# Wide-and-deep recommendation forward pass with gathered and one-hot embedding lookups

A Trainium2 kernel in raw Bass, and a series of changes to it. Each change is traced through the code, then its result is given.

Four large tables and two cross tables are read by indirect DMA from the GpSimd queue, while four small tables are looked up by one-hot matmuls, in two passes ("pairs") of 1024 samples each. For a pass, TensorE spreads each index over the partitions into PSUM, ScalarE copies it to `idx_bc`, VectorE builds `onehot`, and TensorE multiplies by the split tables into three rotating `look_ps` banks. The joined rows are transposed in `tr_ps` and split into high and low parts, and then go through two hidden layers that alternate between the two `mm_ps` banks (the last half step uses `tr_ps[0]`), block by block of 512 samples. The second pass is threaded through the block loop by slot tables. Every cross-engine order rests on explicit semaphore waits, mostly on running counts, such as `index_spread`, `index_copied`, `rows_summed` or `layer_high`.

## The inputs

The reference program's inputs, by name, type and shape:

~~~text
r_dense: float32 [2048, 13]
r_s0: int32 [2048]
r_s1: int32 [2048]
r_s2: int32 [2048]
r_s3: int32 [2048]
r_s4: int32 [2048]
r_s5: int32 [2048]
r_s6: int32 [2048]
r_s7: int32 [2048]
L0_rec_E0: float32 [125000, 64]
L0_rec_E1: float32 [25000, 64]
L0_rec_E2: float32 [12500, 64]
L0_rec_E3: float32 [375, 64]
L0_rec_E4: float32 [375, 64]
L0_rec_E5: float32 [1000, 64]
L0_rec_E6: float32 [500, 64]
L0_rec_E7: float32 [100, 64]
L0_rec_w0: float32 [125000, 1]
L0_rec_w1: float32 [25000, 1]
L0_rec_w2: float32 [12500, 1]
L0_rec_w3: float32 [375, 1]
L0_rec_w4: float32 [375, 1]
L0_rec_w5: float32 [1000, 1]
L0_rec_w6: float32 [500, 1]
L0_rec_w7: float32 [100, 1]
L0_rec_wc0: float32 [140625, 1]
L0_rec_wc1: float32 [500000, 1]
L0_rec_Wd_deep: float32 [13, 64]
L0_rec_Wd_wide: float32 [13, 1]
L0_rec_W1: float32 [576, 512]
L0_rec_W2: float32 [512, 256]
L0_rec_W3: float32 [256, 1]
L0_rec_bias: float32 [1, 1]
~~~

## The kernel

This version passes the check below.

~~~python
import numpy as np
import concourse.bass as bass
from concourse import mybir
from contextlib import ExitStack
P = 128
BATCH = 2048
D = 64
ND = 13
VOCABS = [125000, 25000, 12500, 375, 375, 1000, 500, 100]
H1, H2 = 512, 256
GATHERED = [0, 1, 2, 5]
LOOKED_UP = [3, 4, 6, 7]
FIELDS = GATHERED + LOOKED_UP
NG, NL, NF = len(GATHERED), len(LOOKED_UP), len(FIELDS)
ROW = D + 1
CROSSES = [(3, 4), (5, 6)]
NX = len(CROSSES)
SPLIT = 3
TILES = BATCH // P
BLOCK = 512
BT = BLOCK // P
BLOCKS = BATCH // BLOCK
PAIR = 2 * BLOCK
PT = 2 * BT
CHUNKS = [-(-VOCABS[f] // P) for f in LOOKED_UP]
CHUNK0 = [sum(CHUNKS[:i]) for i in range(NL)]
NCH = sum(CHUNKS)
GROUPS = [[0, 1], [2, 3]]
NGR = len(GROUPS)
UNITS = NGR * PT
BUILT = [c + n for c, n in zip(CHUNK0, CHUNKS)]
LOOK_BANKS = 3
SPREADS = NL * 2
KB = NF * D // P
TURN_ORDER = [2, 0, 3, 1]
M1, M2 = H1 // P, H2 // P
TURNS = M1 + M2
NROWS = SPLIT * SPLIT * ND
DFOLD = 8
WDENSE_AFTER, FIRST_TURN_AFTER = [10, 12], 12
MERGED = 10
WARM_UP = 8
SPREAD_SLOTS = [range(0, 3), range(3, 6), range(6, 8)]
ONEHOT_SLOTS = [range(0, 0), range(0, 3), range(3, 6), range(6, 8), range(8, 11)]
LOOK_SLOTS = [range(0, 0)] * 3 + [range(0, 3), range(3, 6), range(6, 9), range(9, 12), range(12, 14),
                                  range(14, 16)]
def slot(slots, n):
    return slots[n] if n < len(slots) else range(0)
def program(nc, index, dense_t, big, small, wc, wd_deep_t, wd_wide, w1, w2, w3, bias, out):
    f32, bf16, f16, i32 = mybir.dt.float32, mybir.dt.bfloat16, mybir.dt.float16, mybir.dt.int32
    f32r = mybir.dt.float32r
    ALU, ACT, AX = mybir.AluOpType, mybir.ActivationFunctionType, mybir.AxisListType
    dense_dram = nc.dram_tensor("dense_dram", (SPLIT, ND, BATCH), bf16, kind="Internal").ap()
    with ExitStack() as ctx:
        def sb(name, shape, dt):
            return ctx.enter_context(nc.sbuf_tensor(name, shape, dt))
        def pb(name, shape):
            return ctx.enter_context(nc.psum_tensor(name, shape, f32))
        def sem(name):
            return ctx.enter_context(nc.semaphore(name))
        idx_raw = sb("idx_raw", [P, NF, TILES], i32)
        idx_f = sb("idx_f", [P, NF + NX, TILES], f32)
        idx_wrap = sb("idx_wrap", [P, NF + NX, TILES], f32)
        idx_sum = sb("idx_sum", [P, NF + NX, TILES], f32)
        vocab = sb("vocab", [P, NF + NX, TILES], f32)
        vocab_last = sb("vocab_last", [P, NF + NX, TILES], f32)
        idx_gather = sb("idx_gather", [P, NG, TILES], i32)
        idx_cross = sb("idx_cross", [P, NX, TILES], i32)
        idx_look = sb("idx_look", [P, NL, TILES], f16)
        idx_bc = sb("idx_bc", [P, NL, PAIR], f16)
        zero = sb("zero", [P, P], f32)
        zero16 = sb("zero16", [P, BLOCK], bf16)
        ident = sb("ident", [P, P], f32)
        ident16 = sb("ident16", [P, P], f16)
        row_id = sb("row_id", [P, max(CHUNKS)], f32)
        table = sb("table", [P, NCH, ROW], f32)
        table_parts = sb("table_parts", [P, NCH, SPLIT, ROW], bf16)
        onehot = sb("onehot", [P, NCH, PAIR], bf16)
        dense_sb = sb("dense_sb", [ND * DFOLD, BATCH // DFOLD], f32)
        dense_parts = sb("dense_parts", [ND * DFOLD, SPLIT, BATCH // DFOLD], bf16)
        dense_stack = sb("dense_stack", [NROWS, BATCH], bf16)
        wd_sb = sb("wd_sb", [D, ND], f32)
        wd_rep = sb("wd_rep", [D, SPLIT * SPLIT, ND], f32)
        take_rest = sb("take_rest", [NROWS, SPLIT - 1], f32)
        w1d_sb = sb("w1d_sb", [D, H1], f32)
        wdense = sb("wdense", [NROWS, H1 + 1], f32)
        wdense_parts = sb("wdense_parts", [NROWS, SPLIT - 1, H1 + 1], bf16)
        wdense_stack = sb("wdense_stack", [NROWS, H1 + 1], bf16)
        w1_sb = sb("w1_sb", [P, KB, H1], f32)
        w1_hi = sb("w1_hi", [P, KB, H1], f32r)
        w1_lo = sb("w1_lo", [P, KB, H1], f32r)
        w2_sb = sb("w2_sb", [P, M1, H2], f32)
        w2_hi = sb("w2_hi", [P, M1, H2], f32r)
        w2_lo = sb("w2_lo", [P, M1, H2], f32r)
        w3_sb = sb("w3_sb", [P, M2], f32)
        bias_sb = sb("bias_sb", [P, 1], f32)
        x = sb("x", [P, TILES, NF * ROW], f32)
        xt_hi = [sb(f"xt_hi{h}", [P, KB, BLOCK], f32r) for h in range(2)]
        xt_lo = [sb(f"xt_lo{h}", [P, KB, BLOCK], f32r) for h in range(2)]
        h1_hi = sb("h1_hi", [P, M1, BLOCK], f32r)
        h1_lo = sb("h1_lo", [P, M1, BLOCK], f32r)
        h2 = sb("h2", [P, M2, BLOCK], f32)
        h2_first = sb("h2_first", [P, BLOCK], f32)
        h2_w3 = sb("h2_w3", [P, BLOCK], f32)
        ones = sb("ones", [P, 1], f32)
        wide = sb("wide", [P, TILES], f32)
        cross = sb("cross", [P, NX, TILES], f32)
        cross_sum = sb("cross_sum", [P, TILES], f32)
        wide_sum = sb("wide_sum", [P, TILES], f32)
        result = sb("result", [P, TILES], f32)
        look_ps = [pb(f"look_ps{k}", [P, BLOCK]) for k in range(LOOK_BANKS)]
        tr_ps = [pb(f"tr_ps{k}", [P, BLOCK]) for k in range(2)]
        mm_ps = [pb(f"mm_ps{k}", [P, BLOCK]) for k in range(2)]
        deep_ps = pb("deep_ps", [P, 2, TILES])
        index_loaded = sem("index_loaded")
        table_loaded = [sem(f"table_loaded{k}") for k in range(2)]
        dense_loaded = sem("dense_loaded")
        wd_loaded = sem("wd_loaded")
        wide_weight_loaded = sem("wide_weight_loaded")
        wd_replicated = sem("wd_replicated")
        take_rest_ready = sem("take_rest_ready")
        ones_ready = sem("ones_ready")
        w1_loaded = sem("w1_loaded")
        w2_loaded = sem("w2_loaded")
        w3_loaded = sem("w3_loaded")
        bias_loaded = sem("bias_loaded")
        zero_ready = sem("zero_ready")
        warm_up_ready = sem("warm_up_ready")
        ident_ready = sem("ident_ready")
        row_id_ready = sem("row_id_ready")
        vocab_ready = sem("vocab_ready")
        index_ready = sem("index_ready")
        index_spread = sem("index_spread")
        index_copied = sem("index_copied")
        wdense_done = sem("wdense_done")
        wdense_copied = sem("wdense_copied")
        table_a_rounded = sem("table_a_rounded")
        table_first_ready = sem("table_first_ready")
        table_rounded, table_rest, table_last = sem("table_rounded"), sem("table_rest"), sem("table_last")
        dense_rounded, dense_rest, dense_last = sem("dense_rounded"), sem("dense_rest"), sem("dense_last")
        wdense_rounded, wdense_rest, wdense_last = sem("wdense_rounded"), sem("wdense_rest"), sem("wdense_last")
        dense_stored = sem("dense_stored")
        dense_stacked = sem("dense_stacked")
        w1_high = sem("w1_high")
        w1_low = sem("w1_low")
        w2_high = sem("w2_high")
        w2_low = sem("w2_low")
        rows_gathered = [[sem(f"rows_gathered{b}_{k}") for k in range(NG // 2)] for b in range(BLOCKS)]
        cross_gathered = sem("cross_gathered")
        onehot_ready = sem("onehot_ready")
        looked_up = sem("looked_up")
        rows_copied = sem("rows_copied")
        rows_summed = sem("rows_summed")
        turned = sem("turned")
        turned_high = sem("turned_high")
        turned_low = sem("turned_low")
        layer_done = sem("layer_done")
        layer1_low = sem("layer1_low")
        layer_high = sem("layer_high")
        dense_wide_done = sem("dense_wide_done")
        h2_used = sem("h2_used")
        h2_summed = sem("h2_summed")
        deep_done = sem("deep_done")
        wide_ready = sem("wide_ready")
        vector_step = sem("vector_step")
        result_ready = sem("result_ready")
        result_stored = sem("result_stored")
        CA = CHUNK0[GROUPS[0][-1]] + CHUNKS[GROUPS[0][-1]]
        table_a, table_a_parts = table[:, 0:CA], [table_parts[:, 0:CA, i, :] for i in range(SPLIT)]
        table_b, table_b_parts = table[:, CA:], [table_parts[:, CA:, i, :] for i in range(SPLIT)]
        dense_in, dense_in_parts = dense_sb[:], [dense_parts[:, i, :] for i in range(SPLIT)]
        def unit(n):
            return n // PT, n % PT
        def halves(b, m):
            return (0, 1) if (b, m) == (BLOCKS - 1, M2 - 1) else (None,)
        def samples(half):
            return slice(0, BLOCK) if half is None else slice(half * BLOCK // 2, (half + 1) * BLOCK // 2)
        def result_bank(n, half=None):
            return tr_ps[0] if half == 1 else mm_ps[n % 2]
        def merged(pair, n):
            return pair == 0 and n < MERGED
        def written(pair, n):
            kind = merged(pair, n)
            count = sum(merged(p, i) == kind for p in range(pair + 1) for i in range(UNITS if p < pair else n + 1))
            return (rows_copied if kind else rows_summed), count
        def turns_after(b, m):
            return [(), (0,), (1,), (), (2,), (3,)][m] if b + 1 < BLOCKS else ()
        def spread_bank(pair, n):
            return (look_ps + tr_ps + mm_ps + tr_ps)[n] if pair == 0 else look_ps[n % LOOK_BANKS]
        block = ctx.enter_context(nc.Block())
        @block.sync
        def _(sp):
            sp.dma_start(idx_raw[:], index).then_inc(index_loaded, 16)
            sp.dma_start(table[:, 0:CA], small[:, 0:CA]).then_inc(table_loaded[0], 16)
            sp.dma_start(table[:, CA:], small[:, CA:]).then_inc(table_loaded[1], 16)
            sp.dma_start(wd_sb[:], wd_deep_t).then_inc(wd_loaded, 16)
            sp.dma_start(w1d_sb[:], w1[0:D, :]).then_inc(wd_loaded, 16)
            sp.dma_start(dense_sb[:], dense_t.rearrange("k (b n) -> (k b) n", b=DFOLD)).then_inc(dense_loaded, 16)
            sp.dma_start(w1_sb[:], w1[D:, :].rearrange("(k p) n -> p k n", p=P)).then_inc(w1_loaded, 16)
            sp.dma_start(w2_sb[:], w2.rearrange("(k p) n -> p k n", p=P)).then_inc(w2_loaded, 16)
            for r in range(0, NROWS, ND):
                sp.dma_start(wdense[r:r + ND, H1:H1 + 1], wd_wide).then_inc(wide_weight_loaded, 16)
            sp.dma_start(w3_sb[:], w3).then_inc(w3_loaded, 16)
            sp.dma_start(bias_sb[:], bias.to_broadcast([P, 1])).then_inc(bias_loaded, 16)
            sp.wait_ge(dense_last, 1)
            sp.dma_start(dense_dram.rearrange("s k (b n) -> (k b) s n", b=DFOLD), dense_parts[:])\
              .then_inc(dense_stored, 16)
            sp.wait_ge(dense_stored, 16)
            for b in range(SPLIT):
                r = b * SPLIT * ND
                sp.dma_start(dense_stack[r:r + SPLIT * ND, :], dense_dram.rearrange("s k n -> (s k) n"))\
                  .then_inc(dense_stacked, 16)
            sp.wait_ge(result_ready, 1)
            sp.dma_start(out, result[:]).then_inc(result_stored, 16)
            sp.wait_ge(result_stored, 16)
        @block.gpsimd
        def _(pool):
            nc.gpsimd.memset(zero[:], 0.0).then_inc(zero_ready, 1)
            nc.gpsimd.iota(row_id[:], pattern=[[P, max(CHUNKS)]], base=0, channel_multiplier=1,
                           allow_small_or_imprecise_dtypes=True).then_inc(row_id_ready, 1)
            pool.wait_ge(zero_ready, 1)
            for m in (ident16, ident):
                nc.gpsimd.affine_select(out=m[:], in_=zero[:], compare_op=ALU.not_equal, fill=1.0, base=0,
                                        pattern=[[-1, P]], channel_multiplier=1).then_inc(ident_ready, 1)
            nc.gpsimd.memset(ones[:], 1.0).then_inc(ones_ready, 1)
            pool.wait_ge(index_ready, 2)
            for b in range(BLOCKS):
                for pair in range(NG // 2):
                    for t in range(b * BT, (b + 1) * BT):
                        for g in (2 * pair, 2 * pair + 1):
                            nc.gpsimd.indirect_dma_start(
                                out=x[:, t, g * ROW:(g + 1) * ROW], out_offset=None, in_=big[g],
                                in_offset=bass.IndirectOffsetOnAxis(ap=idx_gather[:, g, t:t + 1], axis=0),
                            ).then_inc(rows_gathered[b][pair], 16)
            pool.wait_ge(index_ready, 3)
            for c in range(NX):
                for t in range(TILES):
                    nc.gpsimd.indirect_dma_start(
                        out=cross[:, c, t:t + 1], out_offset=None, in_=wc[c],
                        in_offset=bass.IndirectOffsetOnAxis(ap=idx_cross[:, c, t:t + 1], axis=0),
                    ).then_inc(cross_gathered, 16)
        @block.scalar
        def _(act):
            def copy_spread(pair, n):
                i, h = n // 2, n % 2
                act.wait_ge(index_spread, pair * SPREADS + n + 1)
                if pair and h == 0:
                    act.wait_ge(onehot_ready, BUILT[i])
                nc.scalar.copy(idx_bc[:, i, h * BLOCK:(h + 1) * BLOCK], spread_bank(pair, n)[:])\
                    .then_inc(index_copied, 1)
            def turned_hi(b, q):
                n = b * KB + q
                act.wait_ge(turned, n + 1)
                nc.scalar.copy(xt_hi[b % 2][:, TURN_ORDER[q], :], tr_ps[n % 2][:]).then_inc(turned_high, 1)
            def relu(n, dst, half=None):
                act.wait_ge(layer_done, n + 1 + (half == 1))
                s = samples(half)
                nc.scalar.activation(dst[:, s], result_bank(n, half)[:, s], ACT.Relu).then_inc(layer_high, 1)
            def weight_high(q):
                g = TURN_ORDER[q]
                nc.scalar.copy(w1_hi[:, g, :], w1_sb[:, g, :]).then_inc(w1_high, 1)
            def copy_rows(n):
                k, t = unit(n)
                lo, hi = (NG + GROUPS[k][0]) * ROW, (NG + GROUPS[k][-1] + 1) * ROW
                act.wait_ge(looked_up, n + 1)
                nc.scalar.copy(x[:, t, lo:hi], look_ps[n % LOOK_BANKS][:, 0:hi - lo]).then_inc(rows_copied, 1)
            act.wait_ge(table_loaded[0], 16)
            nc.scalar.copy(table_a_parts[0], table_a).then_inc(table_a_rounded, 1)
            for n in range(4):
                copy_spread(0, n)
            act.wait_ge(table_loaded[1], 16)
            nc.scalar.copy(table_b_parts[0], table_b).then_inc(table_rounded, 1)
            for n in range(4, SPREADS):
                copy_spread(0, n)
            act.wait_ge(wd_loaded, 32)
            nc.scalar.copy(wd_rep[:], wd_sb[:].unsqueeze(1).to_broadcast([D, SPLIT * SPLIT, ND]))\
                .then_inc(wd_replicated, 1)
            act.wait_ge(table_rest, 1)
            nc.scalar.copy(table_b_parts[1], table_b).then_inc(table_rounded, 1)
            copy_rows(0)
            copy_rows(1)
            act.wait_ge(dense_loaded, 16)
            nc.scalar.copy(dense_in_parts[0], dense_in).then_inc(dense_rounded, 1)
            act.wait_ge(w1_loaded, 16)
            weight_high(0)
            copy_rows(2)
            copy_rows(3)
            act.wait_ge(dense_rest, 1)
            nc.scalar.copy(dense_in_parts[1], dense_in).then_inc(dense_rounded, 1)
            copy_rows(4)
            copy_rows(5)
            weight_high(1)
            act.wait_ge(wdense_done, 1)
            nc.scalar.copy(wdense[:, 0:H1], mm_ps[1][0:NROWS, :]).then_inc(wdense_copied, 1)
            act.wait_ge(wdense_copied, 1)
            act.wait_ge(wide_weight_loaded, 16 * SPLIT * SPLIT)
            copy_rows(6)
            copy_rows(7)
            nc.scalar.copy(wdense_parts[:, 0, :], wdense[:]).then_inc(wdense_rounded, 1)
            for n in range(PT, MERGED):
                copy_rows(n)
            act.wait_ge(wdense_rest, 1)
            nc.scalar.copy(wdense_parts[:, 1, :], wdense[:]).then_inc(wdense_rounded, 1)
            turned_hi(0, 0)
            weight_high(2)
            turned_hi(0, 1)
            weight_high(3)
            turned_hi(0, 2)
            act.wait_ge(w2_loaded, 16)
            nc.scalar.copy(w2_hi[:], w2_sb[:]).then_inc(w2_high, 1)
            turned_hi(0, 3)
            for b in range(BLOCKS):
                for m in range(M1):
                    n = b * TURNS + m
                    relu(n, h1_hi[:, m, :])
                    for k in slot(SPREAD_SLOTS, n):
                        copy_spread(1, k)
                    for g in turns_after(b, m):
                        turned_hi(b + 1, g)
                for m in range(M2):
                    if b > 0:
                        act.wait_ge(h2_used, (b - 1) * M2 + m + 1)
                    for half in halves(b, m):
                        relu(b * TURNS + M1 + m, h2[:, m, :], half)
                    for g in turns_after(b, M1 + m):
                        turned_hi(b + 1, g)
        @block.vector
        def _(dve):
            steps = [0]
            def step(ins):
                steps[0] += 1
                ins.then_inc(vector_step, 1)
                dve.wait_ge(vector_step, steps[0])
            nc.vector.memset(zero16[:], 0.0).then_inc(warm_up_ready, 1)
            sizes = [VOCABS[f] for f in FIELDS] + [VOCABS[a] * VOCABS[b] for a, b in CROSSES]
            for k, v in enumerate(sizes):
                nc.vector.memset(vocab[:, k, :], float(v)).then_inc(vocab_ready, 1)
                nc.vector.memset(vocab_last[:, k, :], float(v - 1)).then_inc(vocab_ready, 1)
            dve.wait_ge(index_loaded, 16)
            step(nc.vector.tensor_copy(idx_f[:, 0:NF, :], idx_raw[:]))
            for c, (a, b) in enumerate(CROSSES):
                ins = nc.vector.scalar_tensor_tensor(
                    out=idx_f[:, NF + c, :], in0=idx_f[:, FIELDS.index(a), :], scalar=float(VOCABS[b]),
                    in1=idx_f[:, FIELDS.index(b), :], op0=ALU.mult, op1=ALU.add)
            step(ins)
            dve.wait_ge(vocab_ready, 2 * len(sizes))
            step(nc.vector.scalar_tensor_tensor(out=idx_wrap[:], in0=idx_f[:], scalar=0.0, in1=vocab[:],
                                                op0=ALU.is_lt, op1=ALU.mult))
            step(nc.vector.tensor_tensor(idx_sum[:], idx_wrap[:], idx_f[:], ALU.add))
            for dst, lo, hi in ((idx_look, NG, NF), (idx_gather, 0, NG), (idx_cross, NF, NF + NX)):
                nc.vector.scalar_tensor_tensor(out=dst[:], in0=idx_sum[:, lo:hi], scalar=0.0,
                                               in1=vocab_last[:, lo:hi], op0=ALU.max, op1=ALU.min)\
                    .then_inc(index_ready, 1)
            def build_onehot(pair, chunks):
                for c in chunks:
                    i = max(k for k in range(NL) if CHUNK0[k] <= c)
                    if c == CHUNK0[i]:
                        dve.wait_ge(index_copied, pair * SPREADS + 2 * i + 2)
                    nc.vector.tensor_scalar(
                        onehot[:, c, :], idx_bc[:, i, :], row_id[:, c - CHUNK0[i]:c - CHUNK0[i] + 1],
                        None, ALU.is_equal).then_inc(onehot_ready, 1)
            def weight_low(dst, src, hi, ready, count, done):
                dve.wait_ge(ready, count)
                nc.vector.tensor_tensor(dst, src, hi.bitcast(f32), ALU.subtract).then_inc(done, 1)
            def w1_low_part(q):
                g = TURN_ORDER[q]
                weight_low(w1_lo[:, g, :], w1_sb[:, g, :], w1_hi[:, g, :], w1_high, q + 1, w1_low)
            def sum_parts(pair, n):
                k, t = unit(n)
                group = GROUPS[k]
                dve.wait_ge(looked_up, pair * UNITS + n + 1)
                nc.vector.tensor_reduce(
                    x[:, pair * PT + t, (NG + group[0]) * ROW:(NG + group[-1] + 1) * ROW]
                    .rearrange("p (f n) -> p f n", n=ROW),
                    look_ps[n % LOOK_BANKS][:, 0:len(group) * SPLIT * ROW]
                    .rearrange("p (f c n) -> p f n c", c=SPLIT, n=ROW), AX.X, ALU.add,
                ).then_inc(rows_summed, 1)
            def turned_lo(b, q):
                n, g = b * KB + q, TURN_ORDER[q]
                dve.wait_ge(turned_high, n + 1)
                nc.vector.tensor_tensor(xt_lo[b % 2][:, g, :], tr_ps[n % 2][:], xt_hi[b % 2][:, g, :].bitcast(f32),
                                        ALU.subtract).then_inc(turned_low, 1)
            def relu_lo(b, m):
                n = b * TURNS + m
                dve.wait_ge(layer_high, n + 1)
                nc.vector.scalar_tensor_tensor(out=h1_lo[:, m, :], in0=mm_ps[n % 2][:], scalar=0.0,
                                               in1=h1_hi[:, m, :].bitcast(f32), op0=ALU.max,
                                               op1=ALU.subtract).then_inc(layer1_low, 1)
            def beside(n):
                build, sums = list(slot(ONEHOT_SLOTS, n)), list(slot(LOOK_SLOTS, n))
                for k in range(max(len(build), len(sums))):
                    for q in sums[k:k + 1]:
                        sum_parts(1, q)
                    build_onehot(1, build[k:k + 1])
            def weigh(b):
                if b == 0:
                    dve.wait_ge(w3_loaded, 16)
                dve.wait_ge(layer_high, b * TURNS + M1 + 1)
                nc.vector.tensor_scalar(h2_first[:], h2[:, 0, :], w3_sb[:, 0:1], None, ALU.mult).then_inc(h2_used, 1)
                dve.wait_ge(h2_used, b * M2 + 1)
                if b > 0:
                    dve.wait_ge(deep_done, b)
                for half in halves(b, 1):
                    dve.wait_ge(layer_high, b * TURNS + M1 + 2 + (half == 1))
                    s = samples(half)
                    nc.vector.scalar_tensor_tensor(out=h2_w3[:, s], in0=h2[:, 1, s], scalar=w3_sb[:, 1:2],
                                                   in1=h2_first[:, s], op0=ALU.mult, op1=ALU.add)\
                        .then_inc(h2_used, 1)
            dve.wait_ge(table_a_rounded, 1)
            step(nc.vector.tensor_tensor(table_a, table_a, table_a_parts[0], ALU.subtract))
            step(nc.vector.tensor_copy(table_a_parts[1], table_a))
            nc.vector.tensor_tensor(table_a_parts[2], table_a, table_a_parts[1], ALU.subtract)\
                .then_inc(table_first_ready, 1)
            dve.wait_ge(row_id_ready, 1)
            build_onehot(0, range(0, CA))
            dve.wait_ge(table_rounded, 1)
            nc.vector.tensor_tensor(table_b, table_b, table_b_parts[0], ALU.subtract).then_inc(table_rest, 1)
            build_onehot(0, range(CA, NCH))
            for part in range(1, SPLIT):
                nc.vector.tensor_scalar(take_rest[:, part - 1:part], row_id[0:NROWS, 0:1], float(part * SPLIT * ND), -1.0,
                                        ALU.is_ge, ALU.mult).then_inc(take_rest_ready, 1)
            dve.wait_ge(table_rounded, 2)
            dve.wait_ge(table_rest, 1)
            nc.vector.tensor_tensor(table_b_parts[2], table_b, table_b_parts[1], ALU.subtract).then_inc(table_last, 1)
            dve.wait_ge(dense_rounded, 1)
            nc.vector.tensor_tensor(dense_in, dense_in, dense_in_parts[0], ALU.subtract).then_inc(dense_rest, 1)
            w1_low_part(0)
            dve.wait_ge(dense_rounded, 2)
            dve.wait_ge(dense_rest, 1)
            nc.vector.tensor_tensor(dense_in_parts[2], dense_in, dense_in_parts[1], ALU.subtract).then_inc(dense_last, 1)
            w1_low_part(1)
            for n in range(MERGED, UNITS):
                sum_parts(0, n)
                if n == WDENSE_AFTER[0]:
                    dve.wait_ge(wdense_rounded, 1)
                    dve.wait_ge(take_rest_ready, SPLIT - 1)
                    nc.vector.scalar_tensor_tensor(out=wdense[:], in0=wdense_parts[:, 0, :],
                                                   scalar=take_rest[:, 0:1], in1=wdense[:],
                                                   op0=ALU.mult, op1=ALU.add).then_inc(wdense_rest, 1)
                if n == WDENSE_AFTER[1]:
                    dve.wait_ge(wdense_rounded, 2)
                    dve.wait_ge(wdense_rest, 1)
                    nc.vector.scalar_tensor_tensor(out=wdense_stack[:], in0=wdense_parts[:, 1, :],
                                                   scalar=take_rest[:, 1:2], in1=wdense[:],
                                                   op0=ALU.mult, op1=ALU.add).then_inc(wdense_last, 1)
                if n == FIRST_TURN_AFTER + 1:
                    turned_lo(0, 0)
            turned_lo(0, 1)
            w1_low_part(2)
            turned_lo(0, 2)
            w1_low_part(3)
            turned_lo(0, 3)
            for b in range(BLOCKS):
                for m in range(M1):
                    n = b * TURNS + m
                    relu_lo(b, m)
                    if n == 0:
                        weight_low(w2_lo[:], w2_sb[:], w2_hi[:], w2_high, 1, w2_low)
                    beside(n)
                    if m == 0 and b > 0:
                        weigh(b - 1)
                    for g in turns_after(b, m):
                        turned_lo(b + 1, g)
                for m in range(M2):
                    beside(b * TURNS + M1 + m)
                    for g in turns_after(b, M1 + m):
                        turned_lo(b + 1, g)
            for b in range(BLOCKS):
                for k in range(NG // 2):
                    dve.wait_ge(rows_gathered[b][k], 16 * 2 * BT)
            for pair, n in ((0, MERGED - 1), (1, UNITS - 1)):
                dve.wait_ge(*written(pair, n))
            nc.vector.tensor_reduce(
                wide[:], x[:].rearrange("p t (g n) -> p t g n", n=2 * ROW)[:, :, :, 0:2 * ROW:2 * ROW - 1],
                AX.XY, ALU.add).then_inc(wide_ready, 1)
            dve.wait_ge(wide_ready, 1)
            dve.wait_ge(dense_wide_done, 1)
            step(nc.vector.tensor_tensor(wide[:], wide[:], deep_ps[:, 1, :], ALU.add))
            dve.wait_ge(cross_gathered, 16 * NX * TILES)
            step(nc.vector.tensor_tensor(cross_sum[:], cross[:, 0, :], cross[:, 1, :], ALU.add))
            dve.wait_ge(bias_loaded, 16)
            step(nc.vector.scalar_tensor_tensor(out=wide_sum[:], in0=cross_sum[:], scalar=bias_sb[:, 0:1],
                                                in1=wide[:], op0=ALU.add, op1=ALU.add))
            weigh(BLOCKS - 1)
            dve.wait_ge(deep_done, BLOCKS + 1)
            nc.vector.tensor_tensor(result[:], wide_sum[:], deep_ps[:, 0, :], ALU.add).then_inc(result_ready, 1)
        @block.tensor
        def _(pe):
            def spread_index(pair, n):
                i, h = n // 2, n % 2
                bank = spread_bank(pair, n)
                if pair == 0:
                    before = [k for k in range(n) if spread_bank(0, k) is bank]
                    if before:
                        pe.wait_ge(index_copied, before[-1] + 1)
                elif n >= LOOK_BANKS:
                    pe.wait_ge(index_copied, pair * SPREADS + n - LOOK_BANKS + 1)
                else:
                    pe.wait_ge(*written(0, UNITS - LOOK_BANKS + n))
                for s in range(BT):
                    t = pair * PT + h * BT + s
                    last = nc.tensor.matmul(bank[:, s * P:(s + 1) * P],
                                            idx_look[:, i, t:t + 1].to_broadcast([P, P]), ident16[:],
                                            start=True, stop=True)
                last.then_inc(index_spread, 1)
            def look_up(pair, n):
                k, t = unit(n)
                if n == PT and pair == 0:
                    pe.wait_ge(table_last, 1)
                if n >= LOOK_BANKS:
                    pe.wait_ge(*written(pair, n - LOOK_BANKS))
                else:
                    pe.wait_ge(index_copied, n + 1 if pair == 0 else 2 * SPREADS)
                group = GROUPS[k]
                for i in group:
                    if t == 0:
                        pe.wait_ge(onehot_ready, pair * NCH + BUILT[i])
                    rows = table_parts[:, CHUNK0[i]:CHUNK0[i] + CHUNKS[i], :, :]
                    if merged(pair, n):
                        at = (i - group[0]) * ROW
                        passes = [(c, rows[:, c, p, :]) for c in range(CHUNKS[i]) for p in range(SPLIT)]
                    else:
                        at = (i - group[0]) * SPLIT * ROW
                        passes = [(c, rows[:, c, :, :].rearrange("p c n -> p (c n)")) for c in range(CHUNKS[i])]
                    for q, (c, part) in enumerate(passes):
                        last = nc.tensor.matmul(look_ps[n % LOOK_BANKS][:, at:at + part.shape[-1]],
                                                onehot[:, CHUNK0[i] + c, t * P:(t + 1) * P], part,
                                                start=q == 0, stop=q == len(passes) - 1)
                last.then_inc(looked_up, 1)
            def turn(b, q):
                n, g = b * KB + q, TURN_ORDER[q]
                if g < NG // 2:
                    pe.wait_ge(rows_gathered[b][g], 16 * 2 * BT)
                else:
                    pe.wait_ge(*written(b // 2, (g - NG // 2 + 1) * PT - 1))
                if n >= 2:
                    pe.wait_ge(turned_low, n - 1)
                else:
                    pe.wait_ge(index_copied, SPREADS)
                for s in range(BT):
                    last = nc.tensor.transpose(tr_ps[n % 2][:, s * P:(s + 1) * P],
                                               x[:, b * BT + s, 2 * g * ROW + 1:2 * g * ROW + 1 + 2 * D], ident[:])
                last.then_inc(turned, 1)
            def wait_bank(n):
                if n >= 2:
                    pe.wait_ge(layer_high, n - 1)
                    b, m = (n - 2) // TURNS, (n - 2) % TURNS
                    if m < M1:
                        pe.wait_ge(layer1_low, b * M1 + m + 1)
            def product(dst, w_hi, w_lo, a_hi, a_lo, start, stop):
                nc.tensor.matmul(dst, w_hi, a_hi, start=start, stop=False)
                nc.tensor.matmul(dst, w_hi, a_lo, start=False, stop=False)
                return nc.tensor.matmul(dst, w_lo, a_hi, start=False, stop=stop)
            def layer1(b, m, blocks=range(KB)):
                n = b * TURNS + m
                if 0 in blocks:
                    wait_bank(n)
                    nc.tensor.matmul(mm_ps[n % 2][:], wdense_stack[:, m * P:(m + 1) * P],
                                     dense_stack[:, b * BLOCK:(b + 1) * BLOCK], start=True, stop=False)
                c = slice(m * P, (m + 1) * P)
                for q in blocks:
                    g = TURN_ORDER[q]
                    if b == 0 and m == 0:
                        pe.wait_ge(w1_low, q + 1)
                    if m == 0:
                        pe.wait_ge(turned_low, b * KB + q + 1)
                    last = product(mm_ps[n % 2][:], w1_hi[:, g, c], w1_lo[:, g, c], xt_hi[b % 2][:, g, :],
                                   xt_lo[b % 2][:, g, :], False, q == KB - 1)
                if KB - 1 in blocks:
                    last.then_inc(layer_done, 1)
            def layer2(b, m, half=None):
                n = b * TURNS + M1 + m
                if half != 1:
                    wait_bank(n)
                c, s = slice(m * P, (m + 1) * P), samples(half)
                bank = result_bank(n, half)
                for k in range(M1):
                    if m == 0:
                        pe.wait_ge(layer1_low, b * M1 + k + 1)
                    last = product(bank[:, s], w2_hi[:, k, c], w2_lo[:, k, c], h1_hi[:, k, s],
                                   h1_lo[:, k, s], k == 0, k == M1 - 1)
                last.then_inc(layer_done, 1)
            def layer3(b, half=None):
                pe.wait_ge(h2_used, (b + 1) * M2 + (half == 1))
                if b == 0:
                    pe.wait_ge(ones_ready, 1)
                s = samples(half)
                for at in range(s.start, s.stop, P):
                    t = b * BT + at // P
                    last = nc.tensor.matmul(deep_ps[:, 0, t:t + 1], h2_w3[:, at:at + P], ones[:],
                                            start=True, stop=True)
                last.then_inc(deep_done, 1)
            pe.wait_ge(warm_up_ready, 1)
            for _ in range(WARM_UP):
                nc.tensor.matmul(mm_ps[1][:], zero16[:, 0:P], zero16[:], start=True, stop=True)
            pe.wait_ge(ident_ready, 2)
            pe.wait_ge(index_ready, 1)
            for n in range(SPREADS):
                spread_index(0, n)
            pe.wait_ge(table_first_ready, 1)
            for n in range(UNITS):
                look_up(0, n)
                if n == FIRST_TURN_AFTER:
                    turn(0, 0)
                if n == UNITS - 1:
                    turn(0, 1)
                if n == 1:
                    pe.wait_ge(wd_replicated, 1)
                    pe.wait_ge(index_copied, 7)
                    nc.tensor.matmul(mm_ps[1][0:NROWS, :], wd_rep[:].rearrange("p r k -> p (r k)"), w1d_sb[:],
                                     start=True, stop=True).then_inc(wdense_done, 1)
            pe.wait_ge(wdense_last, 1)
            pe.wait_ge(dense_stacked, 16 * SPLIT)
            layer1(0, 0, range(0, 2))
            turn(0, 2)
            layer1(0, 1, range(0, 2))
            for t in range(TILES):
                last = nc.tensor.matmul(deep_ps[:, 1, t:t + 1], dense_stack[:, t * P:(t + 1) * P],
                                        wdense_stack[:, H1:H1 + 1], start=True, stop=True)
            last.then_inc(dense_wide_done, 1)
            layer1(0, 0, range(2, 3))
            turn(0, 3)
            layer1(0, 1, range(2, 3))
            for b in range(BLOCKS):
                for m in range(M1):
                    n = b * TURNS + m
                    layer1(b, m, range(KB - 1, KB) if n < 2 else range(KB))
                    if m == 1 and b > 0:
                        layer3(b - 1)
                    for k in slot(SPREAD_SLOTS, n):
                        spread_index(1, k)
                    for k in slot(LOOK_SLOTS, n):
                        look_up(1, k)
                    for g in turns_after(b, m):
                        turn(b + 1, g)
                if b == 0:
                    pe.wait_ge(w2_low, 1)
                for m in range(M2):
                    for half in halves(b, m):
                        layer2(b, m, half)
                    for k in slot(LOOK_SLOTS, b * TURNS + M1 + m):
                        look_up(1, k)
                    for q in turns_after(b, M1 + m):
                        turn(b + 1, q)
            for half in range(2):
                layer3(BLOCKS - 1, half)
def kernel(**inputs):
    import concourse.bacc as bacc
    from concourse.bass_utils import run_bass_kernel_spmd
    a = {k: np.ascontiguousarray(v) for k, v in inputs.items()}
    table = {}
    for k, f in enumerate(FIELDS):
        row = [a[f"L0_rec_w{f}"], a[f"L0_rec_E{f}"]]
        table[f] = np.concatenate(row if k % 2 == 0 else row[::-1], axis=1)
    index = np.stack([a[f"r_s{f}"].reshape(TILES, P) for f in FIELDS])
    small = np.concatenate([np.pad(table[f], ((0, -VOCABS[f] % P), (0, 0))) for f in LOOKED_UP])
    w1 = a["L0_rec_W1"].reshape(1 + NF, D, H1)[[0] + [1 + f for f in FIELDS]].reshape(-1, H1)
    arrays = {
        "index": index.transpose(2, 0, 1),
        "dense_t": a["r_dense"].T,
        "small": small.reshape(NCH, P, ROW).transpose(1, 0, 2),
        "wd_deep_t": a["L0_rec_Wd_deep"].T,
        "wd_wide": a["L0_rec_Wd_wide"],
        "w1": w1,
        "w2": a["L0_rec_W2"],
        "w3": a["L0_rec_W3"].reshape(M2, P).T,
        "bias": a["L0_rec_bias"],
    }
    for f in GATHERED:
        arrays[f"rows{f}"] = table[f]
    for c in range(NX):
        arrays[f"wc{c}"] = a[f"L0_rec_wc{c}"]
    arrays = {f"in_{k}_dram": np.ascontiguousarray(v) for k, v in arrays.items()}
    nc = bacc.Bacc("TRN2", target_bir_lowering=False, num_devices=1)
    ap = {k: nc.dram_tensor(k, v.shape, mybir.dt.from_np(v.dtype), kind="ExternalInput").ap()
          for k, v in arrays.items()}
    out = nc.dram_tensor("out_dram", (P, TILES), mybir.dt.float32, kind="ExternalOutput").ap()
    def one(name):
        return ap[f"in_{name}_dram"]
    program(nc, one("index"), one("dense_t"), [one(f"rows{f}") for f in GATHERED], one("small"),
            [one(f"wc{c}") for c in range(NX)], one("wd_deep_t"), one("wd_wide"), one("w1"), one("w2"),
            one("w3"), one("bias"), out)
    r = run_bass_kernel_spmd(nc, [arrays], core_ids=[0])
    return np.ascontiguousarray(r.results[0]["out_dram"].T).reshape(BATCH, 1)
~~~

## The check

Each version is built for the chip and then run in the instruction-level simulator with its race detector on. The run must end, and the outputs must be finite and agree with the reference within bounds. A version can fail by a data race (a PSUM bank conflict among them), a semaphore race, a deadlock, NaN or inf, wrong values, a read of memory that it has not written, or a refusal by the build. The simulator fills memory that was never written with NaN and refuses most reads of bytes that still belong to an earlier tile.

## Change 1, to the kernel above

~~~diff
--- before.py
+++ after.py
@@ -186,7 +186,7 @@
         def turns_after(b, m):
             return [(), (0,), (1,), (), (2,), (3,)][m] if b + 1 < BLOCKS else ()
         def spread_bank(pair, n):
-            return (look_ps + tr_ps + mm_ps + tr_ps)[n] if pair == 0 else look_ps[n % LOOK_BANKS]
+            return (look_ps + tr_ps + mm_ps + tr_ps)[n] if pair == 0 else look_ps[(UNITS + n) % LOOK_BANKS]
         block = ctx.enter_context(nc.Block())
         @block.sync
         def _(sp):
~~~

The change makes `spread_bank` pick the bank of a second-pair spread by `(UNITS + n) % LOOK_BANKS` in place of `n % LOOK_BANKS`. Two things are to be checked: whether each of the first three `spread_index(1, n)` waits for the last reader of the `look_ps` bank it overwrites, and whether `look_up(1, n)` writes a bank only after `copy_spread` has read it.

In the first pass unit `n` sits in `look_ps[n % LOOK_BANKS]`, so units 13, 14 and 15 occupy banks 1, 2 and 0. All three lie past `MERGED`, so `sum_parts` is their reader, and `rows_summed` counts units 10 to 15 as 1 to 6. The first three spreads wait on `written(0, UNITS - LOOK_BANKS + n)`, which is `rows_summed` at 4, 5 and 6. With `UNITS` at 16 they now write banks 1, 2 and 0. Each therefore waits for exactly the unit it overwrites.

From spread 3 on, the wait is `index_copied` at 8 + n - 2, the copy of spread n - 3, and (16 + n) % 3 puts both in one bank. `copy_spread` goes through the same `spread_bank`, so it reads the bank that was written.

`look_up(1, 0)` to `look_up(1, 2)` wait for `index_copied` at `2 * SPREADS`, 16. Each pair makes 8 copies, so 16 means every spread has been read. Later units wait on `written(1, n - LOOK_BANKS)`, the sum of the unit before them in their bank.

Verdict: it passes the check.

Result: the version passed the check.

## Change 2, to the kernel above

~~~diff
--- before.py
+++ after.py
@@ -37,6 +37,14 @@
 TURNS = M1 + M2
 NROWS = SPLIT * SPLIT * ND
 DFOLD = 8
+WDENSE_AFTER, FIRST_TURN_AFTER = [10, 12], 12
+MERGED = 10
+WARM_UP = 8
+ONEHOT_SLOTS = [range(0, 3), range(3, 6), range(6, 8), range(8, 11)]
+LOOK_SLOTS = [range(0, 0)] * 2 + [range(0, 2), range(2, 4), range(4, 7), range(7, 10), range(10, 12), range(12, 14),
+                                  range(14, 16)]
+def slot(slots, n):
+    return slots[n] if n < len(slots) else range(0)
 WDENSE_AFTER, FIRST_TURN_AFTER = [10, 12], 12
 MERGED = 10
 WARM_UP = 8
@@ -305,16 +313,19 @@
             weight_high(2)
             turned_hi(0, 1)
             weight_high(3)
+            copy_spread(1, 0)
             turned_hi(0, 2)
+            copy_spread(1, 1)
+            copy_spread(1, 2)
+            turned_hi(0, 3)
+            for n in range(3, SPREADS):
+                copy_spread(1, n)
             act.wait_ge(w2_loaded, 16)
             nc.scalar.copy(w2_hi[:], w2_sb[:]).then_inc(w2_high, 1)
-            turned_hi(0, 3)
             for b in range(BLOCKS):
                 for m in range(M1):
                     n = b * TURNS + m
                     relu(n, h1_hi[:, m, :])
-                    for k in slot(SPREAD_SLOTS, n):
-                        copy_spread(1, k)
                     for g in turns_after(b, m):
                         turned_hi(b + 1, g)
                 for m in range(M2):
@@ -454,7 +465,7 @@
                 for m in range(M1):
                     n = b * TURNS + m
                     relu_lo(b, m)
-                    if n == 0:
+                    if n == 1:
                         weight_low(w2_lo[:], w2_sb[:], w2_hi[:], w2_high, 1, w2_low)
                     beside(n)
                     if m == 0 and b > 0:
@@ -476,12 +487,12 @@
             dve.wait_ge(wide_ready, 1)
             dve.wait_ge(dense_wide_done, 1)
             step(nc.vector.tensor_tensor(wide[:], wide[:], deep_ps[:, 1, :], ALU.add))
+            weigh(BLOCKS - 1)
             dve.wait_ge(cross_gathered, 16 * NX * TILES)
             step(nc.vector.tensor_tensor(cross_sum[:], cross[:, 0, :], cross[:, 1, :], ALU.add))
             dve.wait_ge(bias_loaded, 16)
             step(nc.vector.scalar_tensor_tensor(out=wide_sum[:], in0=cross_sum[:], scalar=bias_sb[:, 0:1],
                                                 in1=wide[:], op0=ALU.add, op1=ALU.add))
-            weigh(BLOCKS - 1)
             dve.wait_ge(deep_done, BLOCKS + 1)
             nc.vector.tensor_tensor(result[:], wide_sum[:], deep_ps[:, 0, :], ALU.add).then_inc(result_ready, 1)
         @block.tensor
@@ -611,24 +622,31 @@
                                      start=True, stop=True).then_inc(wdense_done, 1)
             pe.wait_ge(wdense_last, 1)
             pe.wait_ge(dense_stacked, 16 * SPLIT)
-            layer1(0, 0, range(0, 2))
+            layer1(0, 0, range(0, 1))
+            spread_index(1, 0)
             turn(0, 2)
-            layer1(0, 1, range(0, 2))
+            layer1(0, 1, range(0, 1))
+            spread_index(1, 1)
+            layer1(0, 0, range(1, 2))
+            spread_index(1, 2)
+            layer1(0, 1, range(1, 2))
             for t in range(TILES):
                 last = nc.tensor.matmul(deep_ps[:, 1, t:t + 1], dense_stack[:, t * P:(t + 1) * P],
                                         wdense_stack[:, H1:H1 + 1], start=True, stop=True)
             last.then_inc(dense_wide_done, 1)
+            turn(0, 3)
             layer1(0, 0, range(2, 3))
-            turn(0, 3)
+            spread_index(1, 3)
+            spread_index(1, 4)
             layer1(0, 1, range(2, 3))
+            for n in range(5, SPREADS):
+                spread_index(1, n)
             for b in range(BLOCKS):
                 for m in range(M1):
                     n = b * TURNS + m
                     layer1(b, m, range(KB - 1, KB) if n < 2 else range(KB))
                     if m == 1 and b > 0:
                         layer3(b - 1)
-                    for k in slot(SPREAD_SLOTS, n):
-                        spread_index(1, k)
                     for k in slot(LOOK_SLOTS, n):
                         look_up(1, k)
                     for g in turns_after(b, m):
~~~

The change moves the second-pair spreads and their copies ahead of the block loop, inserts slot tables above the existing ones, and shifts the `w2_lo` subtraction and `weigh(BLOCKS - 1)`. Two things are to be checked: whether `spread_index(1, 0)` writes its `look_ps` bank only after `sum_parts` has read the unit held there, and whether `index_copied` and `turned_high` waits can all be met in the new order.

`sum_parts(0, 15)` reads `look_ps[15 % LOOK_BANKS]`, bank 0, and gives the sixth increment of `rows_summed`. `spread_index(1, 0)` writes `look_ps[n % LOOK_BANKS]`, bank 0 as well, after `written(0, UNITS - LOOK_BANKS + n)`. That is `rows_summed` at 4, which covers units 10 to 13.

The call now stands right after `layer1(0, 0, range(0, 1))`, whose latest vector wait is `turned_low` at 1. VectorE runs `turned_lo(0, 0)` after unit 13 and before units 14 and 15. The wait for `rows_summed` at 6 belongs to `turn(0, 2)`, which is issued after this spread. TensorE may therefore write bank 0 while VectorE still reads unit 15 there. The Trainium skill's page "PSUM — Partial Sum Buffer" states that such a pair is not arbitrated and corrupts data.

The second place closes. Spreads 0 to 2 need no `index_copied` of their own pass, `turn(0, 3)` precedes spread 3, and spreads 3 to 7 need 9 to 13, which copies 0 to 4 supply. No wait is circular; the unordered write of bank 0 is the fault.

Verdict: it fails with a data race.

Result: the version failed with a data race.

~~~text
PsumBankConflict: PSUM bank conflict (core 0): PE WRITE(look_ps0) and the earlier DVE READ(look_ps0) both use PSUM bank 0, partitions 0-31, and nothing orders them: the earlier instruction is DVE instruction #60 and engine PE is only synchronized with DVE instructions through #58. Two engines may not access one 2048-byte PSUM bank within the same 32-partition quadrant at the same time, reads included and whether or not their bytes overlap (here partitions 0-127 on DVE and 0-127 on PE): the bank is one single-ported RAM per partition and the hardware does not arbitrate. On trn2 the NEFF runs to completion and NRT reports TRAINIUM_NC_ERROR_TYPE_PSUM_COLLISION (NRT_EXEC_COMPLETED_WITH_ERR, code 1004), a colliding read can return corrupted data and a colliding Activation or DVE write is mostly dropped; measured for every pairing of a PE write, an Activation read or write and a DVE read or write in one block, clean across quadrants and across banks. Order the two with a semaphore wait, or put them on different banks. (neuron-cc's scheduler fences such pairs, in a pass concourse does not run; Tile serializes the accesses to each PSUM bank.)
[cut]
~~~

## Change 3, to the kernel above

This one passes the check and is taken as given; some later changes start from it.

~~~diff
--- before.py
+++ after.py
@@ -37,6 +37,14 @@
 TURNS = M1 + M2
 NROWS = SPLIT * SPLIT * ND
 DFOLD = 8
+WDENSE_AFTER, FIRST_TURN_AFTER = [10, 12], 12
+MERGED = 10
+WARM_UP = 8
+ONEHOT_SLOTS = [range(0, 3), range(3, 6), range(6, 8), range(8, 11)]
+LOOK_SLOTS = [range(0, 0)] * 2 + [range(0, 2), range(2, 4), range(4, 7), range(7, 10), range(10, 12), range(12, 14),
+                                  range(14, 16)]
+def slot(slots, n):
+    return slots[n] if n < len(slots) else range(0)
 WDENSE_AFTER, FIRST_TURN_AFTER = [10, 12], 12
 MERGED = 10
 WARM_UP = 8
~~~

## Change 4, on top of change 3

~~~diff
--- before.py
+++ after.py
@@ -194,7 +194,7 @@
         def turns_after(b, m):
             return [(), (0,), (1,), (), (2,), (3,)][m] if b + 1 < BLOCKS else ()
         def spread_bank(pair, n):
-            return (look_ps + tr_ps + mm_ps + tr_ps)[n] if pair == 0 else look_ps[n % LOOK_BANKS]
+            return (look_ps + tr_ps + mm_ps + tr_ps)[n] if pair == 0 else look_ps[(UNITS + n) % LOOK_BANKS]
         block = ctx.enter_context(nc.Block())
         @block.sync
         def _(sp):
@@ -313,10 +313,15 @@
             weight_high(2)
             turned_hi(0, 1)
             weight_high(3)
+            copy_spread(1, 0)
             turned_hi(0, 2)
+            copy_spread(1, 1)
+            copy_spread(1, 2)
+            turned_hi(0, 3)
+            for n in range(3, SPREADS):
+                copy_spread(1, n)
             act.wait_ge(w2_loaded, 16)
             nc.scalar.copy(w2_hi[:], w2_sb[:]).then_inc(w2_high, 1)
-            turned_hi(0, 3)
             for b in range(BLOCKS):
                 for m in range(M1):
                     n = b * TURNS + m
@@ -462,7 +467,7 @@
                 for m in range(M1):
                     n = b * TURNS + m
                     relu_lo(b, m)
-                    if n == 0:
+                    if n == 1:
                         weight_low(w2_lo[:], w2_sb[:], w2_hi[:], w2_high, 1, w2_low)
                     beside(n)
                     if m == 0 and b > 0:
@@ -484,12 +489,12 @@
             dve.wait_ge(wide_ready, 1)
             dve.wait_ge(dense_wide_done, 1)
             step(nc.vector.tensor_tensor(wide[:], wide[:], deep_ps[:, 1, :], ALU.add))
+            weigh(BLOCKS - 1)
             dve.wait_ge(cross_gathered, 16 * NX * TILES)
             step(nc.vector.tensor_tensor(cross_sum[:], cross[:, 0, :], cross[:, 1, :], ALU.add))
             dve.wait_ge(bias_loaded, 16)
             step(nc.vector.scalar_tensor_tensor(out=wide_sum[:], in0=cross_sum[:], scalar=bias_sb[:, 0:1],
                                                 in1=wide[:], op0=ALU.add, op1=ALU.add))
-            weigh(BLOCKS - 1)
             dve.wait_ge(deep_done, BLOCKS + 1)
             nc.vector.tensor_tensor(result[:], wide_sum[:], deep_ps[:, 0, :], ALU.add).then_inc(result_ready, 1)
         @block.tensor
@@ -619,24 +624,31 @@
                                      start=True, stop=True).then_inc(wdense_done, 1)
             pe.wait_ge(wdense_last, 1)
             pe.wait_ge(dense_stacked, 16 * SPLIT)
-            layer1(0, 0, range(0, 2))
+            layer1(0, 0, range(0, 1))
+            spread_index(1, 0)
             turn(0, 2)
-            layer1(0, 1, range(0, 2))
+            layer1(0, 1, range(0, 1))
+            spread_index(1, 1)
+            layer1(0, 0, range(1, 2))
+            spread_index(1, 2)
+            layer1(0, 1, range(1, 2))
             for t in range(TILES):
                 last = nc.tensor.matmul(deep_ps[:, 1, t:t + 1], dense_stack[:, t * P:(t + 1) * P],
                                         wdense_stack[:, H1:H1 + 1], start=True, stop=True)
             last.then_inc(dense_wide_done, 1)
+            turn(0, 3)
             layer1(0, 0, range(2, 3))
-            turn(0, 3)
+            spread_index(1, 3)
+            spread_index(1, 4)
             layer1(0, 1, range(2, 3))
+            for n in range(5, SPREADS):
+                spread_index(1, n)
             for b in range(BLOCKS):
                 for m in range(M1):
                     n = b * TURNS + m
                     layer1(b, m, range(KB - 1, KB) if n < 2 else range(KB))
                     if m == 1 and b > 0:
                         layer3(b - 1)
-                    for k in slot(SPREAD_SLOTS, n):
-                        spread_index(1, k)
                     for k in slot(LOOK_SLOTS, n):
                         look_up(1, k)
                     for g in turns_after(b, m):
~~~

The change renumbers the second-pair spread banks, places those spreads and copies before the block loop, drops the spread loop on the tensor engine, and shifts the `w2_lo` subtraction and `weigh(BLOCKS - 1)`. Two things are to be checked: whether each `spread_index(1, k)` is met by exactly one `copy_spread(1, k)`, and whether `idx_bc` and the `look_ps` banks stay untouched by copies once `build_onehot` and `look_up` use them.

TensorE issues each second-pair spread once: 0, 1 and 2 among the early `layer1` pieces, 3 and 4 after `layer1(0, 0, range(2, 3))`, then 5 to 7. ScalarE now calls `copy_spread(1, 0)` to `copy_spread(1, 7)` before its block loop. That loop still holds `for k in slot(SPREAD_SLOTS, n):` with `copy_spread(1, k)`, another 3 + 3 + 2 calls. Each spread is thus copied twice, and the repeats pass their waits, since `index_spread` is already on its way to 16.

The highest `index_copied` that TensorE awaits before `layer_done` rises is 13, in `spread_index(1, 7)`. Through `relu`, that orders the repeats of 0 to 4 after their first copies. The repeat of 5, at step 1, writes `idx_bc[:, 2, 512:1024]` again, and no wait covers increment 14, the first copy of 5. Issue order on ScalarE's queue is no wait for the first write to finish, so the two writes race.

A second fault is earlier in the program: the repeat of 0 reads bank 1, which now holds spread 6. It is ordered, so it would surface only in the output values, and the race is met first.

Verdict: it fails with a data race.

Result: the version failed with a data race.

~~~text
RaceCondition: Single-core race (core 0)
WRITE(idx_bc) without proper synchronization with prior op WRITE(idx_bc) which is Activation instruction #41, but this WRITE is only synchronized with Activation instructions through #40.
Prior Instruction I-466 : ACT TensorCopy wait:S[index_spread]>=14 out=[dt.float16@idx_bc_set+2560:[[4096, 128], [1, 512]]] in=[dt.float32@look_ps0_set:[[512, 128], [1, 512]]]  update:S[index_copied]++1
Current Instruction I-492 : ACT TensorCopy wait:S[index_spread]>=14 out=[dt.float16@idx_bc_set+2560:[[4096, 128], [1, 512]]] in=[dt.float32@look_ps0_set:[[512, 128], [1, 512]]]  update:S[index_copied]++1
~~~

## Change 5, on top of change 3

~~~diff
--- before.py
+++ after.py
@@ -194,7 +194,7 @@
         def turns_after(b, m):
             return [(), (0,), (1,), (), (2,), (3,)][m] if b + 1 < BLOCKS else ()
         def spread_bank(pair, n):
-            return (look_ps + tr_ps + mm_ps + tr_ps)[n] if pair == 0 else look_ps[n % LOOK_BANKS]
+            return (look_ps + tr_ps + mm_ps + tr_ps)[n] if pair == 0 else look_ps[(UNITS + n) % LOOK_BANKS]
         block = ctx.enter_context(nc.Block())
         @block.sync
         def _(sp):
@@ -313,16 +313,19 @@
             weight_high(2)
             turned_hi(0, 1)
             weight_high(3)
+            copy_spread(1, 0)
             turned_hi(0, 2)
+            copy_spread(1, 1)
+            copy_spread(1, 2)
+            turned_hi(0, 3)
+            for n in range(3, SPREADS):
+                copy_spread(1, n)
             act.wait_ge(w2_loaded, 16)
             nc.scalar.copy(w2_hi[:], w2_sb[:]).then_inc(w2_high, 1)
-            turned_hi(0, 3)
             for b in range(BLOCKS):
                 for m in range(M1):
                     n = b * TURNS + m
                     relu(n, h1_hi[:, m, :])
-                    for k in slot(SPREAD_SLOTS, n):
-                        copy_spread(1, k)
                     for g in turns_after(b, m):
                         turned_hi(b + 1, g)
                 for m in range(M2):
@@ -484,12 +487,12 @@
             dve.wait_ge(wide_ready, 1)
             dve.wait_ge(dense_wide_done, 1)
             step(nc.vector.tensor_tensor(wide[:], wide[:], deep_ps[:, 1, :], ALU.add))
+            weigh(BLOCKS - 1)
             dve.wait_ge(cross_gathered, 16 * NX * TILES)
             step(nc.vector.tensor_tensor(cross_sum[:], cross[:, 0, :], cross[:, 1, :], ALU.add))
             dve.wait_ge(bias_loaded, 16)
             step(nc.vector.scalar_tensor_tensor(out=wide_sum[:], in0=cross_sum[:], scalar=bias_sb[:, 0:1],
                                                 in1=wide[:], op0=ALU.add, op1=ALU.add))
-            weigh(BLOCKS - 1)
             dve.wait_ge(deep_done, BLOCKS + 1)
             nc.vector.tensor_tensor(result[:], wide_sum[:], deep_ps[:, 0, :], ALU.add).then_inc(result_ready, 1)
         @block.tensor
@@ -619,24 +622,31 @@
                                      start=True, stop=True).then_inc(wdense_done, 1)
             pe.wait_ge(wdense_last, 1)
             pe.wait_ge(dense_stacked, 16 * SPLIT)
-            layer1(0, 0, range(0, 2))
+            layer1(0, 0, range(0, 1))
+            spread_index(1, 0)
             turn(0, 2)
-            layer1(0, 1, range(0, 2))
+            layer1(0, 1, range(0, 1))
+            spread_index(1, 1)
+            layer1(0, 0, range(1, 2))
+            spread_index(1, 2)
+            layer1(0, 1, range(1, 2))
             for t in range(TILES):
                 last = nc.tensor.matmul(deep_ps[:, 1, t:t + 1], dense_stack[:, t * P:(t + 1) * P],
                                         wdense_stack[:, H1:H1 + 1], start=True, stop=True)
             last.then_inc(dense_wide_done, 1)
+            turn(0, 3)
             layer1(0, 0, range(2, 3))
-            turn(0, 3)
+            spread_index(1, 3)
+            spread_index(1, 4)
             layer1(0, 1, range(2, 3))
+            for n in range(5, SPREADS):
+                spread_index(1, n)
             for b in range(BLOCKS):
                 for m in range(M1):
                     n = b * TURNS + m
                     layer1(b, m, range(KB - 1, KB) if n < 2 else range(KB))
                     if m == 1 and b > 0:
                         layer3(b - 1)
-                    for k in slot(SPREAD_SLOTS, n):
-                        spread_index(1, k)
                     for k in slot(LOOK_SLOTS, n):
                         look_up(1, k)
                     for g in turns_after(b, m):
~~~

The change renumbers the second-pair spread banks, moves those spreads and their copies from the block loop to before it, and calls `weigh(BLOCKS - 1)` earlier. Two things are to be checked: whether `spread_index(1, n)` for the first three `n` waits for the `sum_parts` that last reads its bank, and whether the scalar and tensor engines order `copy_spread`, `turned_hi`, `spread_index` and `turn` without a circular wait.

Units 13, 14 and 15 of the first pass lie in `look_ps` banks 1, 2 and 0, and their `sum_parts` raise `rows_summed` to 4, 5 and 6. Spreads 0, 1 and 2 use (16 + n) % 3, banks 1, 2 and 0, and wait for `rows_summed` at 4, 5 and 6. Each wait names the reader of its own bank, so the earlier position in the program needs no other order.

TensorE runs spread 0, `turn(0, 2)`, spreads 1 and 2, `turn(0, 3)`, then spreads 3 to 7. ScalarE runs copy 0, `turned_hi(0, 2)`, copies 1 and 2, `turned_hi(0, 3)`, then copies 3 to 7: the same order. `turn(0, 2)` and `turn(0, 3)` need `turned_low` at 1 and 2, which come from turns 0 and 1. Spreads 3 to 7 need `index_copied` at 9 to 13, copies 0 to 4. Every wait points backwards, so there is no circle.

`weigh(BLOCKS - 1)` still follows the `step` that reads `deep_ps[:, 1, :]`, and `layer3(BLOCKS - 1, half)` writes that bank only once `h2_used` reaches 8.

Verdict: it passes the check.

Result: the version passed the check.

## Change 6, on top of change 5

~~~diff
--- before.py
+++ after.py
@@ -465,7 +465,7 @@
                 for m in range(M1):
                     n = b * TURNS + m
                     relu_lo(b, m)
-                    if n == 0:
+                    if n == 1:
                         weight_low(w2_lo[:], w2_sb[:], w2_hi[:], w2_high, 1, w2_low)
                     beside(n)
                     if m == 0 and b > 0:
@@ -634,19 +634,17 @@
                 last = nc.tensor.matmul(deep_ps[:, 1, t:t + 1], dense_stack[:, t * P:(t + 1) * P],
                                         wdense_stack[:, H1:H1 + 1], start=True, stop=True)
             last.then_inc(dense_wide_done, 1)
+            layer1(0, 0, range(2, 3))
             turn(0, 3)
-            layer1(0, 0, range(2, 3))
-            spread_index(1, 3)
-            spread_index(1, 4)
             layer1(0, 1, range(2, 3))
-            for n in range(5, SPREADS):
-                spread_index(1, n)
             for b in range(BLOCKS):
                 for m in range(M1):
                     n = b * TURNS + m
                     layer1(b, m, range(KB - 1, KB) if n < 2 else range(KB))
                     if m == 1 and b > 0:
                         layer3(b - 1)
+                    for k in slot(SPREAD_SLOTS, n):
+                        spread_index(1, k)
                     for k in slot(LOOK_SLOTS, n):
                         look_up(1, k)
                     for g in turns_after(b, m):
~~~

The change shifts the `w2_lo` subtraction by one step, removes the tensor engine's early spreads from 3 on, and adds the `SPREAD_SLOTS` loop to its block loop. Two things are to be checked: whether the tensor engine issues each `spread_index(1, k)` exactly once, and whether every `index_spread` count that `copy_spread(1, n)` awaits means that spread `n` is in its bank.

TensorE keeps spreads 0, 1 and 2 among the early `layer1` pieces, which takes `index_spread` from 8 to 11. The restored loop starts at `SPREAD_SLOTS[0]`, `range(0, 3)`, so step 0 issues spreads 0, 1 and 2 again and takes the count to 14. Three spreads are issued twice, and the total becomes 19 instead of 16.

ScalarE has no second set of copies. Its `copy_spread(1, 3)` stands before the block loop and waits for `index_spread` at 12, a count now reached by the repeat of spread 0. It then reads bank (16 + 3) % 3 = 1, which holds spread 0, not spread 3.

At step 1 TensorE issues the real `spread_index(1, 3)` into the same bank 1. Its wait is `index_copied` at 9, met by copy 0, and the `layer1(0, 1, range(KB - 1, KB))` before it waits on no copy. Nothing orders this write of `look_ps1` against ScalarE's read. By the Trainium skill's page "PSUM — Partial Sum Buffer", two engines in one bank and quadrant collide, so the copy may return corrupt indices.

Verdict: it fails with a data race.

Result: the version failed with a data race.

~~~text
PsumBankConflict: PSUM bank conflict (core 0): Activation READ(look_ps1) and the earlier PE WRITE(look_ps1) both use PSUM bank 1, partitions 0-31, and nothing orders them: the earlier instruction is PE instruction #331 and engine Activation is only synchronized with PE instructions through #316. Two engines may not access one 2048-byte PSUM bank within the same 32-partition quadrant at the same time, reads included and whether or not their bytes overlap (here partitions 0-127 on PE and 0-127 on Activation): the bank is one single-ported RAM per partition and the hardware does not arbitrate. On trn2 the NEFF runs to completion and NRT reports TRAINIUM_NC_ERROR_TYPE_PSUM_COLLISION (NRT_EXEC_COMPLETED_WITH_ERR, code 1004), a colliding read can return corrupted data and a colliding Activation or DVE write is mostly dropped; measured for every pairing of a PE write, an Activation read or write and a DVE read or write in one block, clean across quadrants and across banks. Order the two with a semaphore wait, or put them on different banks. (neuron-cc's scheduler fences such pairs, in a pass concourse does not run; Tile serializes the accesses to each PSUM bank.)
[cut]
~~~

## Change 7, on top of change 5

~~~diff
--- before.py
+++ after.py
@@ -465,7 +465,7 @@
                 for m in range(M1):
                     n = b * TURNS + m
                     relu_lo(b, m)
-                    if n == 0:
+                    if n == 1:
                         weight_low(w2_lo[:], w2_sb[:], w2_hi[:], w2_high, 1, w2_low)
                     beside(n)
                     if m == 0 and b > 0:
@@ -493,6 +493,7 @@
             dve.wait_ge(bias_loaded, 16)
             step(nc.vector.scalar_tensor_tensor(out=wide_sum[:], in0=cross_sum[:], scalar=bias_sb[:, 0:1],
                                                 in1=wide[:], op0=ALU.add, op1=ALU.add))
+            weigh(BLOCKS - 1)
             dve.wait_ge(deep_done, BLOCKS + 1)
             nc.vector.tensor_tensor(result[:], wide_sum[:], deep_ps[:, 0, :], ALU.add).then_inc(result_ready, 1)
         @block.tensor
~~~

The change runs the `w2_lo` subtraction at `n == 1` instead of `n == 0` and adds a `weigh(BLOCKS - 1)` call after `wide_sum` while the earlier call stays. Two things are to be checked: whether `h2_w3` is written only when no `layer3(BLOCKS - 1, half)` can still be reading it, and whether the `h2_used` wait inside each `weigh` call orders its `h2_first` write before the read.

`weigh(BLOCKS - 1)` runs twice. The first call raises `h2_used` from 6 to 7 with `h2_first`, then to 8 and 9 with the halves of `h2_w3`, which releases both `layer3(BLOCKS - 1, half)`. The second call waits only for `deep_done` at 3, while those two raise it to 4 and 5. Its rewrite of `h2_w3` is unordered against their reads.

In the second call the `h2_first` write raises `h2_used` to 10, but the wait is still `b * M2 + 1` = 7, met by the first call. Nothing separates this write from the `scalar_tensor_tensor` that reads `h2_first[:, s]`. The Trainium skill's page "VectorE: DVE Perf Modes" says the DRAIN after every DVE op does not make a same-engine read-after-write safe. That instruction reads `h2_first` before it writes `h2_w3`, so this race is met first.

Both calls compute equal bytes from unchanged `h2` and `w3_sb`, so a stale read would not alter a chip's result; the ordering rule is what breaks. The `w2_lo` move is sound: TensorE awaits `w2_low` only after block 0's four `layer1` steps.

Verdict: it fails with a data race.

Result: the version failed with a data race.

~~~text
RaceCondition: Single-core race (core 0)
READ(h2_first) without proper synchronization with prior op WRITE(h2_first) which is DVE instruction #135, but this READ is only synchronized with DVE instructions through #134.
Prior Instruction I-812 : DVE TensorScalarPtr wait:S[layer_high]>=23 out=[dt.float32@h2_first_set:[[512, 128], [1, 512]]] in=[dt.float32@h2_set:[[1024, 128], [1, 512]], dt.float32@w3_sb_set:[[2, 128], [1, 1]]] op0=AluOpType.mult reverse0=False op1=AluOpType.bypass reverse1=False apply_transpose=False is_tensor_scalar_addr=False is_scalar_tensor_tensor=False is_tensor_tensor_scan=False negate_second_output=False  update:S[h2_used]++1
[cut]
~~~
